# A change to a kernel

A Trainium2 kernel in raw Bass. Each change is traced through the code before it is run; then its result is given, and at the end why.

## The inputs

From the reference program:

~~~python
kernel_name = 'mk_seq_preln_d1_jaxref_r4_7795d9'
~~~

The reference program's inputs, by name, type and shape:

~~~text
L0_attn_x: float32 [16, 512, 256]
L0_attn_mask: int32 [2, 512]
L0_attn_Wq: float32 [256, 256]
L0_attn_Wk: float32 [256, 256]
L0_attn_Wv: float32 [256, 256]
L0_attn_gq: float32 [16]
L0_attn_bq: float32 [16]
L0_attn_gk: float32 [16]
L0_attn_bk: float32 [16]
L0_attn_Wo: float32 [256, 256]
L0_attn_bo: float32 [256]
L0_ffn_w_ln1: float32 [256]
L0_ffn_Wq: float32 [256, 1024]
L0_ffn_Wkva: float32 [256, 64]
L0_ffn_Wkvb: float32 [32, 512]
L0_ffn_Wo: float32 [1024, 256]
L0_ffn_w_ln2: float32 [256]
L0_ffn_Wgate: float32 [256, 8]
L0_ffn_expert_bias: float32 [8]
L0_ffn_Wg: float32 [8, 256, 128]
L0_ffn_Wu: float32 [8, 256, 128]
L0_ffn_Wd: float32 [8, 128, 256]
L0_ffn_sWg: float32 [1, 256, 128]
L0_ffn_sWu: float32 [1, 256, 128]
L0_ffn_sWd: float32 [1, 128, 256]
~~~

## The kernel

This version passes the check below. Parts that the changes do not touch are left out, as marked.

~~~python
from contextlib import ExitStack
import numpy as np
import concourse.bass as bass
from concourse import mybir
F32 = mybir.dt.float32
F32R = mybir.dt.float32r
BF16 = mybir.dt.bfloat16
ALU = mybir.AluOpType
ACT = mybir.ActivationFunctionType
AX = mybir.AxisListType
P = 128
NB, L, C = 16, 512, 256
NT = L // P
KC = C // P
H = 16
D = C // H
HP = 32
G = 4
NG = H // G
M = 1
NM = G // M
SPLITS = 6
SLOTS = 8
SD = SPLITS * D
R = 32
DK = 2 * R
E, I = 8, 128
NE = E + 1
EPS = 1e-5
UNITS = NG * NT
FILLS = 11
CHUNKS = 10
S_RING, ST_RING, PAIRS = 3, 3, 3
FILL_AT = ((0, 1), (2, 3), (4, 5), (6, 7), (8,), (9,), (10,), (), (), ())
BLOCKS = NG * NT * (NT + 1) // 2
ACT_COPIES = tuple(n in (2, 5, 8) for n in range(NT * (NT + 1) // 2))
def acts(n):
    return ACT_COPIES[n % len(ACT_COPIES)]
def act_count(n):
    return sum(acts(i) for i in range(n))
ACT_BLOCKS = act_count(BLOCKS)
DVE_BLOCKS = BLOCKS - ACT_BLOCKS
ORDER = (0, 1, 2, 3)
def tile_of(u):
    return ORDER[u % NT]
def first_block(u):
    return u // NT * NT * (NT + 1) // 2 + sum(j + 1 for j in ORDER[:u % NT])
def fill(f):
    if f == 0:
        return 0, (0, 1, 2, 3)
    if f < 3:
        return 1, (2 * f - 2, 2 * f - 1)
    return (2, (f - 3,)) if f < 7 else (3, (f - 7,))
class Signal:
    def __init__(self, sem, per_batch, before=0):
        self.sem, self.per_batch, self.before = sem, per_batch, before
    def at(self, b, n):
        return b * self.per_batch + (self.before + n)
def build(nc, t):
    ctx = ExitStack()
    with ctx:
        _build(nc, ctx, t)
def _build(nc, ctx, dram):
    base = (nc.sbuf_base + 63) // 64 * 64
    place = [base]
    def at(name, shape, dt, offset):
        return nc.alloc_sbuf_tensor_at(name, shape, dt, offset=offset)
    def size(shape, dt):
        n = 2 if dt == BF16 else 4
        for s in shape[1:]:
            n *= s
        return (n + 63) // 64 * 64
    def new(name, shape, dt):
        x = at(name, shape, dt, place[0])
        place[0] += size(shape, dt)
        return x
    wqkv = new("wqkv", [P, 2, KC, 3 * C], F32R)
    woa = new("woa", [P, 2, KC, C], F32R)
    wq2 = new("wq2", [P, 2, KC, H * DK], F32R)
    wkv = new("wkv", [P, 2, KC, 3 * R], F32R)
    wob = new("wob", [P, 2, NG, C], F32R)
    wgu = new("wgu", [P, 2, NE, KC, 2 * I], F32R)
    wd = new("wd", [P, 2, NE, C], F32R)
    wgate = new("wgate", [P, 2, KC, E], F32R)
    ident = new("ident", [P, P], F32)
    ident16 = new("ident16", [P, P], BF16)
    mask16 = new("mask16", [P, P], BF16)
    maskt16 = new("maskt16", [P, P], BF16)
    cosq = new("cosq", [P, NT, R], F32)
    sinq = new("sinq", [P, NT, R], F32)
    coskt = new("coskt", [P, L], F32)
    gam = new("gam", [P, 2, D], F32)
    bet = new("bet", [P, 2, D], F32)
    bo = new("bo", [P, C], F32)
    ebias = new("ebias", [P, E], F32)
    below = new("below", [P, E, E], F32)
    expo = new("expo", [P, NT], F32)
    stats = new("stats", [P, 3, NT, 6], F32)
    mv = new("mv", [P, 3, NT, 2], F32)
    var = new("var", [P, 3, 2, NT], F32)
    rstd = new("rstd", [P, 3, 2, NT], F32)
    squares = new("squares", [P, NT], F32)
    ssq = new("ssq", [P, 2, 2 * H], F32)
    lnv = new("lnv", [P, 2, 2 * H], F32)
    rq = new("rq", [P, 2, 4, 2 * H], F32)
    negmax = new("negmax", [P, UNITS, G], F32)
    nm1 = new("nm1", [P, NG, G, NT], F32)
    nms = new("nms", [P, 2, 2, G * NT], BF16)
    nmt = new("nmt", [2 * G * NT, 2, P], BF16)
    sums = new("sums", [P, UNITS, G], F32)
    rsum = new("rsum", [P, UNITS, G], F32)
    lg = new("lg", [P, NT, E], F32)
    lmax = new("lmax", [P, NT], F32)
    lsh = new("lsh", [P, NT, E], F32)
    pexp = new("pexp", [P, NT, E], F32)
    cmp1 = new("cmp1", [P, NT, E, E], F32)
    cmp2 = new("cmp2", [P, NT, E, E], F32)
    rank = new("rank", [P, NT, E], F32)
    chosen = new("chosen", [P, NT, E], F32)
    den = new("den", [P, NT], F32)
    rden = new("rden", [P, NT], F32)
    comb = new("comb", [P, NT, E], F32)
    arena = place[0]
    x_in = new("x_in", [P, NT, C], F32)
    x1 = new("x1", [P, NT, C], F32)
    xp = new("xp", [P, NT, C], F32)
    region_x = place[0]
    xn = new("xn", [P, NT, C], F32)
    xth = new("xth", [P, KC, L], F32R)
# ... lines 130 to 186 left out
    scores = ctx.enter_context(nc.psum_tensor("scores", [P, 4, 512], F32))
    bank = [scores[:, i] for i in range(4)]
    bank += [ctx.enter_context(nc.psum_tensor(f"bank{i}", [P, 512], F32))[:, :] for i in range(4, 8)]
    def sem(name):
        return ctx.enter_context(nc.semaphore(name))
# ... lines 192 to 237 left out
    qt_dve = Signal(sem("qt_dve"), 2 * NT)
    s1_psum = Signal(sem("s1_psum"), NG * FILLS)
    max1_ready = Signal(sem("max1_ready"), NG * FILLS)
    nms_ready = Signal(sem("nms_ready"), 2 * NG)
    nmt_psum = Signal(sem("nmt_psum"), NG)
    nmt_copied = Signal(sem("nmt_copied"), NG)
    rows_moved = Signal(sem("rows_moved"), 2 * 16 * NG)
    st1_psum = Signal(sem("st1_psum"), NG * CHUNKS)
# ... lines 246 to 263 left out
    rs1_ready = Signal(sem("rs1_ready"), NG)
    otok_ready = Signal(sem("otok_ready"), NG)
    o1_psum = Signal(sem("o1_psum"), KC)
    o1h_ready = Signal(sem("o1h_ready"), KC)
# ... lines 268 to 287 left out
    DVE_LINKS, POOL_LINKS, ACT_LINKS = 28, 18, 4
    block = ctx.enter_context(nc.Block())
    def settle(eng, passed):
        eng.sem_inc(passed, 1)
    class Chain:
        def __init__(self, eng, semaphore, per_batch):
            self.eng, self.sem, self.per_batch = eng, semaphore, per_batch
            self.b, self.n, self.before = 0, 0, None
        def start(self, b):
            if self.before is None:
                self.before = self.n
            self.b, self.n = b, 0
        def link(self, ins):
            self.n += 1
            ins.then_inc(self.sem, 1)
            self.eng.wait_ge(self.sem, self.b * self.per_batch + ((self.before or 0) + self.n))
        def end(self, last):
            assert self.n == self.per_batch - (self.before if last else 0), (self.n, self.per_batch)
    def block_copied(b, n):
        if acts(n):
            return probt_act.sem, probt_act.at(b, act_count(n + 1))
        return probt_dve.sem, probt_dve.at(b, n + 1 - act_count(n + 1))
    XT = (xth, xtl)
    EARLY = (1, 0, 1, 2)
    KV_STEP = 0
    TOKEN_BANK = (2, 4, 4)
    TERMS = ((0, 0), (0, 1), (1, 0))
    SPLIT = ((r_woa, woa, 0), (r_d, wd, 0), (r_qkv, wqkv, 1), (r_wq2, wq2, 2), (r_kva, wkv, 3), (r_wobf, wob, 4),
             (r_gu, wgu, 5), (r_gate, wgate, 6))
    def flat(x):
        s = [f"d{i}" for i in range(len(x.shape) - 1)]
        return x.rearrange(f"p {' '.join(s)} -> p ({' '.join(s)})")
    n_raw = [0]
    @block.sync
    def _(sp):
        def load(dst, src):
            sp.dma_start(dst, src).then_inc(raw_loaded, 16)
            n_raw[0] += 16
# ... lines 326 to 361 left out
        def move_rows(b):
            for g in range(NG):
                sp.wait_ge(nmt_copied.sem, nmt_copied.at(b, g + 1))
                for part in range(2):
                    row = SD + part
                    sp.dma_start(qkt[row:row + 1, g * G:(g + 1) * G, :].rearrange("o h (j q) -> o (h j) q", j=NT),
                                 nmt[part * G * NT:(part + 1) * G * NT, g % 2]).then_inc(rows_moved.sem, 16)
# ... lines 369 to 387 left out
        def root(b, stage, n, count):
            pool.wait_ge(var_ready.sem, var_ready.at(b, count))
            nc.gpsimd.tensor_tensor(rstd[:, stage, n], var[:, stage, n], expo[:, :], ALU.pow).then_inc(rstd_ready.sem, 1)
        def spread_sums(b):
            for g in range(NG):
                pool.wait_ge(rsum_ready.sem, rsum_ready.at(b, g + 1))
                if g > 0:
                    pool.wait_ge(rsumt_psum.sem, rsumt_psum.at(b, g))
                settle(pool, pool_passed)
                nc.gpsimd.tensor_copy(rexp[:, :, :, :], rsum[:, g * NT:(g + 1) * NT].unsqueeze(3).to_broadcast([P, NT, G, HP])).then_inc(rexp_ready.sem, 1)
                if g == NG - 1:
                    break
                pool.wait_ge(oth_ready.sem, oth_ready.at(b, g + 1))
                nc.gpsimd.tensor_tensor(otl[:, g], onm[:, :], oth[:, g].bitcast(F32), ALU.subtract).then_inc(otl_ready.sem, 1)
# ... lines 402 to 436 left out
                if n == KV_STEP + 1:
                    pool.wait_ge(kv_copied.sem, kv_copied.at(b, 1))
                    chain.link(nc.gpsimd.tensor_tensor(ka[R:2 * R], kf[R:2 * R], coskt[R:2 * R], ALU.mult))
                if n == KV_STEP + 2:
                    chain.link(nc.gpsimd.tensor_tensor(kb[R:2 * R], kf[2 * R:3 * R], coskt[2 * R:3 * R], ALU.mult))
                if n == KV_STEP + 3:
                    nc.gpsimd.tensor_tensor(kf[R:2 * R], ka[R:2 * R], kb[R:2 * R], ALU.add).then_inc(kf_ready.sem, 1)
                    pool.wait_ge(kf_ready.sem, kf_ready.at(b, 1))
                if n == KV_STEP + 6:
                    pool.wait_ge(khh_ready.sem, khh_ready.at(b, 1))
                    chain.link(nc.gpsimd.tensor_tensor(kll[0:DK], kf[0:DK], khh[0:DK].bitcast(F32), ALU.subtract))
                if n == KV_STEP + 7:
                    nc.gpsimd.tensor_tensor(kll[DK:2 * DK], kf[0:DK], khh[0:DK].bitcast(F32), ALU.subtract).then_inc(kll_ready.sem, 1)
                    pool.wait_ge(kll_ready.sem, kll_ready.at(b, 1))
            spread_sums(b)
            root(b, 2, 0, 4)
            if not last:
                root(b + 1, 0, 0, 1)
            chain.end(last)
        with pool.Fori(0, NB - 1) as b:
            sequence(b, last=False)
        sequence(NB - 1, last=True)
    @block.tensor
    def _(pe):
        mm = nc.tensor.matmul
        pe.wait_ge(raw_loaded, n_raw[0])
        for k in range(KC):
            for h in range(H):
                last = mm(bank[k][:, h * R:(h + 1) * R], r_wqt[:, h, k * P:(k + 1) * P], r_kvbt[:, h], start=True, stop=True)
        nc.tensor.transpose(bank[4].bitcast(BF16)[:, 0:P], mask16[:, :], ident16[:, :])
        for g in range(NG):
            for q in range(G):
                h = g * G + q
                last = mm(bank[2 + g // 2][q * R:(q + 1) * R, (g % 2) * C:(g % 2 + 1) * C], r_kvbt[:, h], r_wob[:, h], start=True, stop=True)
        last.then_inc(folded_psum, 1)
        pe.wait_ge(weights_ready, len(SPLIT))
        pe.wait_ge(va_zeroed, 2)
        def transpose_tokens(b, stage):
            for t in range(NT):
                pe.wait_ge(xn_ready.sem, xn_ready.at(b, stage * NT + t + 1))
                for k in range(KC):
                    ins = nc.tensor.transpose(bank[TOKEN_BANK[stage] + k][:, t * P:(t + 1) * P], xn[:, t, k * P:(k + 1) * P], ident[:, :])
                    if t == NT - 1:
                        ins.then_inc(xt_psum.sem, 1)
        def hi_split(b, stage):
            pe.wait_ge(xth_ready.sem, xth_ready.at(b, (stage + 1) * KC))
        def lo_split(b, stage):
            pe.wait_ge(xtl_ready.sem, xtl_ready.at(b, (stage + 1) * KC))
        def project_qk(b, t):
            for m, (x_, w_) in enumerate(TERMS):
                if t == 0 and m == 2:
                    lo_split(b, 0)
                for k in range(KC):
                    ins = mm(bank[t][:, :], XT[x_][:, k, t * P:(t + 1) * P], wqkv[:, w_, k, 0:2 * C],
                             start=m == 0 and k == 0, stop=m == 2 and k == KC - 1)
            ins.then_inc(qk_psum.sem, 1)
        def project_v(b, t):
            if t == 0:
                pe.wait_ge(down_added.sem, down_added.at(b, 0))
            for m, (x_, w_) in enumerate(TERMS):
                for k in range(KC):
                    ins = mm(bank[4 + t][:, 0:C], XT[x_][:, k, t * P:(t + 1) * P], wqkv[:, w_, k, 2 * C:3 * C],
                             start=m == 0 and k == 0, stop=m == 2 and k == KC - 1)
            ins.then_inc(v_psum.sem, 1)
        def transpose_stack(b, t):
            pe.wait_ge(stack_ready.sem, stack_ready.at(b, t + 1))
            if t < 2:
                pe.wait_ge(pad_ready.sem, pad_ready.at(b, 2 * t + 2))
            for quad in range(4):
                n = 4 * t + quad
                if n >= 4:
                    copied = stackt_dve if quad % 2 else stackt_act
                    pe.wait_ge(copied.sem, copied.at(b, (n - 4) // 2 + 1))
                else:
                    pe.wait_ge(v_ready.sem, v_ready.at(b, quad + 1))
                out = bank[4 + quad].bitcast(BF16)
                for i in range(8):
                    ins = nc.tensor.transpose(out[:, i * P:(i + 1) * P],
                                              stk[:, t % 2, quad * 8 + i].rearrange("p s d -> p (s d)"), ident16[:, :])
                ins.then_inc(stackt_psum.sem, 1)
        def score_first(b, g, f):
            j, heads = fill(f)
            n = g * FILLS + f
            keys = (j + 1) * P
            out = bank[n % S_RING]
            if n >= S_RING:
                pe.wait_ge(max1_ready.sem, max1_ready.at(b, n - S_RING + 1))
            for i, q in enumerate(heads):
                h = g * G + q
                mm(out[:, i * keys:(i + 1) * keys], qkt[0:SD, h, j * P:(j + 1) * P], qkt[0:SD, H + h, 0:keys], start=i == 0, stop=False)
            r = len(heads)
            diag = out[:, 0:r * keys].rearrange("p (r k) -> p r k", r=r)[:, :, keys - P:keys]
            mm(diag, ident16[:, :], mask16[:, :].unsqueeze(1).to_broadcast([P, r, P]), start=False, stop=True).then_inc(s1_psum.sem, 1)
        def transpose_max(b, g):
            pe.wait_ge(nms_ready.sem, nms_ready.at(b, 2 * g + 2))
            if g >= 2:
                pe.wait_ge(otok_ready.sem, otok_ready.at(b, g - 1))
            nc.tensor.transpose(bank[7].bitcast(BF16)[0:2 * G * NT, 0:P], nms[:, g % 2].rearrange("p a c -> p (a c)"),
                                ident16[:, :]).then_inc(nmt_psum.sem, 1)
        def score_keys(b, g, c):
            pair, kind = divmod(c, 5)
            m = g * CHUNKS + c
            out = bank[S_RING + m % ST_RING]
            if c == 0:
                pe.wait_ge(rows_moved.sem, rows_moved.at(b, 2 * 16 * (g + 1)))
            if m >= ST_RING:
                pe.wait_ge(exp1_ready.sem, exp1_ready.at(b, m - ST_RING + 1))
            h = g * G + 2 * pair
            blocks = out.rearrange("p (r k) -> p r k", r=NT)
            def keys(h, i):
                return qkt[:, H + h, i * P:(i + 1) * P]
            if kind < 2:
                mm(out[:, :], keys(h + kind, 0), qkt[:, h + kind, :], start=True, stop=False)
                diag = blocks[:, 0:1]
            elif kind < 4:
                mm(out[:, 0:3 * P], keys(h + kind - 2, 1), qkt[:, h + kind - 2, P:L], start=True, stop=False)
                mm(out[:, 3 * P:L], keys(h + kind - 2, 3), qkt[:, h + kind - 2, 3 * P:L], start=False, stop=False)
                diag = blocks[:, 0:4:3]
            else:
                mm(out[:, 0:2 * P], keys(h, 2), qkt[:, h, 2 * P:L], start=True, stop=False)
                mm(out[:, 2 * P:L], keys(h + 1, 2), qkt[:, h + 1, 2 * P:L], start=False, stop=False)
                diag = blocks[:, 0:4:2]
            r = diag.shape[1]
            mm(diag, ident16[:, :], maskt16[:, :].unsqueeze(1).to_broadcast([P, r, P]), start=False, stop=True).then_inc(st1_psum.sem, 1)
        def weigh_first(b, g, i):
            if i == 0:
                pe.wait_ge(exp1_ready.sem, exp1_ready.at(b, (g + 1) * CHUNKS))
                if g > 0:
                    pe.wait_ge(osb1_ready.sem, osb1_ready.at(b, g))
            for q in range(G):
                p = pt1[:, (2 * g + q // 2) % PAIRS]
                e = q % 2
                prob_ = (p[:, e, :], p[:, 2 + e, 0:3 * P], p[:, 4, e * 2 * P:(e + 1) * 2 * P], p[:, 2 + e, 3 * P:L])[i]
                ins = mm(bank[6][q * HP:(q + 1) * HP, i * P:L], va[:, i, g * G + q], prob_, start=i == 0, stop=i == NT - 1)
            if i == NT - 1:
                ins.then_inc(pv1_done.sem, 1)
        def attend_first(b):
            for f in range(FILLS):
                score_first(b, 0, f)
            transpose_max(b, 0)
            for g in range(NG):
                for c in range(CHUNKS):
                    score_keys(b, g, c)
                    if g + 1 < NG:
                        for f in FILL_AT[c]:
                            score_first(b, g + 1, f)
                    if g > 0 and c in (2, 3):
                        weigh_first(b, g - 1, 2 * c - 4)
                        weigh_first(b, g - 1, 2 * c - 3)
                    if g == 3 and c == 2:
                        transpose_tok(b, 0)
                    if g > 0 and c == 6:
                        transpose_out(b, g - 1)
                    if g + 1 < NG and c == 8:
                        transpose_max(b, g + 1)
            for i in range(NT):
                weigh_first(b, NG - 1, i)
            project_first(b, 0)
            transpose_out(b, NG - 1)
            transpose_tok(b, 1)
            project_first(b, 1)
        def score(b, u, part):
            g, j = u // NT, tile_of(u)
            n = (j + 1) * P
            m = max(n, 2 * P)
            for q in range(M * part, M * part + M):
                h = g * G + q
                if u > 0:
                    pe.wait_ge(prob_ready.sem, prob_ready.at(b, (u - 1) * G + q + 1))
                tok = qt[:, h, j * P:(j + 1) * P]
                mm(bank[q][:, 0:m], tok, khh[:, 0:m], start=True, stop=False)
                mm(bank[q][:, 0:m], tok, kll[:, 0:m], start=False, stop=False)
                ins = mm(bank[q][:, n - P:n], ident16[:, :], mask16[:, :], start=False, stop=True)
            ins.then_inc(s_psum.sem, 1)
        def transpose_prob(b, u, blocks):
            if 0 in blocks:
                pe.wait_ge(prob_ready.sem, prob_ready.at(b, (u + 1) * G))
            for i in blocks:
                n = first_block(u) + i
                if n >= 2:
                    pe.wait_ge(*block_copied(b, n - 2))
                for q in range(G):
                    ins = nc.tensor.transpose(bank[4 + n % 2][:, q * P:(q + 1) * P], prob[:, u % 2, q, i * P:(i + 1) * P], ident[:, :])
                ins.then_inc(probt_psum.sem, 1)
        def weigh_values(b, u):
            g, j = u // NT, tile_of(u)
            if u % NT == 0 and g > 0:
                pe.wait_ge(osb_ready.sem, osb_ready.at(b, g))
            for i in range(j + 1):
                pe.wait_ge(*block_copied(b, first_block(u) + i))
                for q in range(G):
                    ins = mm(bank[6][q * HP:(q + 1) * HP, j * P:(j + 1) * P], vb[:, i], probt[:, u % 2, i, q * P:(q + 1) * P],
                             start=i == 0, stop=i == j)
            ins.then_inc(pv_done.sem, 1)
        def transpose_out(b, g):
            pe.wait_ge(osb1_ready.sem, osb1_ready.at(b, g + 1))
            if g < 2:
                pe.wait_ge(nmt_copied.sem, nmt_copied.at(b, g + 2))
            elif g == 2:
                pe.wait_ge(o1l_ready.sem, o1l_ready.at(b, 1))
            else:
                pe.wait_ge(otok_ready.sem, otok_ready.at(b, g))
            for j in range(NT):
                ins = nc.tensor.transpose(bank[7][:, j * P:(j + 1) * P], osb[:, j * P:(j + 1) * P], ident[:, :])
            ins.then_inc(outt_psum.sem, 1)
        def transpose_tok(b, k):
            pe.wait_ge(otok_ready.sem, otok_ready.at(b, 2 * k + 2))
            if k == 0:
                pe.wait_ge(nmt_copied.sem, nmt_copied.at(b, NG))
            for t in range(NT):
                ins = nc.tensor.transpose(bank[7][:, t * P:(t + 1) * P], otok[:, t, k * P:(k + 1) * P], ident[:, :])
            ins.then_inc(o1_psum.sem, 1)
        def project_first(b, k):
            for t in range(NT):
                if t == 0:
                    pe.wait_ge(o1h_ready.sem, o1h_ready.at(b, k + 1))
                    pe.wait_ge(o1l_ready.sem, o1l_ready.at(b, k + 1))
                for m, (x_, w_) in enumerate(TERMS):
                    ins = mm(bank[t][:, 0:C], (o1h, o1l)[x_][:, k, t * P:(t + 1) * P], woa[:, w_, k],
                             start=m == 0 and k == 0, stop=m == 2 and k == KC - 1)
                if k == KC - 1:
                    ins.then_inc(y_psum.sem, 1)
        def transpose_sums(b, g):
            pe.wait_ge(rexp_ready.sem, rexp_ready.at(b, g + 1))
            if g > 0:
                pe.wait_ge(onm_ready.sem, onm_ready.at(b, g))
            for j in range(NT):
                ins = nc.tensor.transpose(bank[7][:, ORDER[j] * P:(ORDER[j] + 1) * P], rexp[:, j].rearrange("p q r -> p (q r)"), ident[:, :])
            ins.then_inc(rsumt_psum.sem, 1)
        def attend(b):
            for part in range(NM):
                score(b, 0, part)
            for u in range(UNITS):
                if u + 1 < UNITS:
                    for part in range(NM):
                        score(b, u + 1, part)
                early = EARLY[tile_of(u)]
                transpose_prob(b, u, range(early))
                if u > 0:
                    weigh_values(b, u - 1)
                    if u % NT == 0:
                        transpose_sums(b, u // NT - 1)
                transpose_prob(b, u, range(early, tile_of(u) + 1))
            transpose_sums(b, NG - 1)
            weigh_values(b, UNITS - 1)
            project_out(b, range(NG - 2))
            project_out(b, range(NG - 2, NG))
        def project_out(b, groups):
            for t in range(NT):
                for g in groups:
                    if t == 0:
                        pe.wait_ge(oth_ready.sem, oth_ready.at(b, g + 1))
                        pe.wait_ge(otl_ready.sem, otl_ready.at(b, g + 1))
                    for m, (x_, w_) in enumerate(TERMS):
                        ins = mm(bank[t][:, 0:C], (oth, otl)[x_][:, g, t * P:(t + 1) * P], wob[:, w_, g],
                                 start=m == 0 and g == 0, stop=m == 2 and g == NG - 1)
                if g == NG - 1:
                    ins.then_inc(y_psum.sem, 1)
        def project_kv(b):
            for m, (x_, w_) in enumerate(TERMS):
                for k in range(KC):
                    ins = mm(bank[6][0:3 * R, :], wkv[:, w_, k], XT[x_][:, k], start=m == 0 and k == 0, stop=m == 2 and k == KC - 1)
            ins.then_inc(kv_psum.sem, 1)
        def project_q(b, n):
            t, w = divmod(n, 2)
            if n >= 4:
                pe.wait_ge(nope_ready.sem, nope_ready.at(b, n - 3))
                pe.wait_ge(rot_ready.sem, rot_ready.at(b, n - 3))
            for m, (x_, w_) in enumerate(TERMS):
                if n == 0 and m == 2:
                    lo_split(b, 1)
                for k in range(KC):
                    ins = mm(bank[n % 4][:, :], XT[x_][:, k, t * P:(t + 1) * P], wq2[:, w_, k, w * 512:(w + 1) * 512],
                             start=m == 0 and k == 0, stop=m == 2 and k == KC - 1)
            ins.then_inc(q_psum.sem, 1)
        def transpose_q(b, n):
            pe.wait_ge(qh_ready.sem, qh_ready.at(b, n + 1))
            pe.wait_ge(ql_ready.sem, ql_ready.at(b, n + 1))
            for r in range(2):
                m = 2 * n + r
                if m >= 3:
                    copied = qt_dve if (m - 3) % 2 else qt_act
                    pe.wait_ge(copied.sem, copied.at(b, (m - 3) // 2 + 1))
                for i in range(4):
                    ins = nc.tensor.transpose(bank[(4, 5, 7)[m % 3]][:, i * P:(i + 1) * P],
                                              stq[:, n % 2, 4 * r + i].rearrange("p s d -> p (s d)").bitcast(F32), ident[:, :])
                ins.then_inc(qt_psum.sem, 1)
        def gate_up(b, e):
            s = e % 2
            if e == 1:
                pe.wait_ge(logits_ready.sem, logits_ready.at(b, 1))
            if e >= 2:
                pe.wait_ge(hid_ready.sem, hid_ready.at(b, e - 1))
            for w in range(2):
                for m, (x_, w_) in enumerate(TERMS):
                    for k in range(KC):
                        ins = mm(bank[2 * s + w][:, :], wgu[:, w_, e, k, w * I:(w + 1) * I], XT[x_][:, k],
                                 start=m == 0 and k == 0, stop=m == 2 and k == KC - 1)
            ins.then_inc(gate_up_psum.sem, 1)
        def down(b, e):
            s = e % 2
            pe.wait_ge(hidh_ready.sem, hidh_ready.at(b, e + 1))
            pe.wait_ge(hidl_ready.sem, hidl_ready.at(b, e + 1))
            if e >= 2:
                pe.wait_ge(down_added.sem, down_added.at(b, e - 1))
            for t in range(NT):
                for m, (x_, w_) in enumerate(TERMS):
                    ins = mm(bank[4 + 2 * s + t // 2][:, (t % 2) * C:(t % 2 + 1) * C], (hidh, hidl)[x_][:, s, t * P:(t + 1) * P],
                             wd[:, w_, e], start=m == 0, stop=m == 2)
                if t % 2:
                    ins.then_inc(down_psum.sem, 1)
        def sequence(b, last):
# ... lines 749 to 782 left out
            for m, (x_, w_) in enumerate(TERMS):
                if m == 2:
                    lo_split(b, 2)
                for k in range(KC):
                    ins = mm(bank[3][0:E, :], wgate[:, w_, k], XT[x_][:, k], start=m == 0 and k == 0, stop=m == 2 and k == KC - 1)
            ins.then_inc(gatet_psum.sem, 1)
            pe.wait_ge(gatet_copied.sem, gatet_copied.at(b, 1))
# ... lines 790 to 794 left out
            for e in range(NE):
                if e + 1 < NE:
                    gate_up(b, e + 1)
                elif not last:
                    transpose_tokens(b + 1, 0)
                down(b, e)
# ... lines 801 to 805 left out
    def _(act):
        chain = Chain(act, act_link, ACT_LINKS)
        def copy(out, in_, **k):
            return nc.scalar.activation(out, in_, ACT.Copy, **k)
# ... lines 810 to 815 left out
        def split_tokens(b, stage):
            for k in range(KC):
                act.wait_ge(xt_psum.sem, xt_psum.at(b, stage * KC + k + 1))
                copy(xth[:, k], bank[TOKEN_BANK[stage] + k][:, :]).then_inc(xth_ready.sem, 1)
        def copy_stack(b, t):
            for quad in (0, 2):
                act.wait_ge(stackt_psum.sem, stackt_psum.at(b, 4 * t + quad + 1))
                copy(qkt[:, quad * 8:(quad + 1) * 8, t * P:(t + 1) * P],
                     bank[4 + quad].bitcast(BF16).rearrange("p (h t) -> p h t", h=8)).then_inc(stackt_act.sem, 1)
        def exp_first(b, g, c):
            m = g * CHUNKS + c
            pair = 2 * g + c // 5
            act.wait_ge(st1_psum.sem, st1_psum.at(b, m + 1))
            if pair >= PAIRS:
                act.wait_ge(pv1_done.sem, pv1_done.at(b, (pair - PAIRS) // 2 + 1))
            nc.scalar.activation(pt1[:, pair % PAIRS, c % 5], bank[S_RING + m % ST_RING][:, :], ACT.Exp).then_inc(exp1_ready.sem, 1)
        def copy_out_first(b, g):
            act.wait_ge(pv1_done.sem, pv1_done.at(b, g + 1))
            if g > 0:
                act.wait_ge(outt_psum.sem, outt_psum.at(b, g))
            copy(osb[:, :], bank[6][:, :]).then_inc(osb1_ready.sem, 1)
        def attend_first(b):
            for g in range(NG):
                for c in range(CHUNKS):
                    exp_first(b, g, c)
                    if g > 0 and c == 4:
                        copy_out_first(b, g - 1)
                    if g == 3 and c == 2:
                        split_first(b, 0)
            copy_out_first(b, NG - 1)
            split_first(b, 1)
        def exps(b, u, part):
            j = tile_of(u)
            n = (j + 1) * P
            act.wait_ge(negmax_ready.sem, negmax_ready.at(b, u * NM + part + 1))
            if u >= 2:
                act.wait_ge(probt_psum.sem, probt_psum.at(b, first_block(u - 1)))
            for q in range(M * part, M * part + M):
                nc.scalar.activation(prob[:, u % 2, q, 0:n], bank[q][:, 0:n], ACT.Exp, bias=negmax[:, u, q:q + 1],
                                     accum_out=sums[:, u, q:q + 1]).then_inc(prob_ready.sem, 1)
        def copy_block(b, u, i):
            n = first_block(u) + i
            act.wait_ge(probt_psum.sem, probt_psum.at(b, n + 1))
            if u >= 2:
                act.wait_ge(pv_done.sem, pv_done.at(b, u - 1))
            copy(probt[:, u % 2, i], bank[4 + n % 2][:, :]).then_inc(probt_act.sem, 1)
        def copy_out(b, g):
            act.wait_ge(pv_done.sem, pv_done.at(b, (g + 1) * NT))
            if g > 0:
                act.wait_ge(onm_ready.sem, onm_ready.at(b, g))
            copy(osb[:, :], bank[6][:, :]).then_inc(osb_ready.sem, 1)
        def split_first(b, k):
            act.wait_ge(o1_psum.sem, o1_psum.at(b, k + 1))
            copy(o1h[:, k], bank[7][:, :]).then_inc(o1h_ready.sem, 1)
        def split_out(b, g):
            act.wait_ge(onm_ready.sem, onm_ready.at(b, g + 1))
            copy(oth[:, g], onm[:, :]).then_inc(oth_ready.sem, 1)
        def attend(b):
            for u in range(UNITS + 1):
                mine = []
                if u < UNITS:
                    for part in range(NM // 2):
                        exps(b, u, part)
                if u % NT == 1 and u > NT:
                    copy_out(b, u // NT - 1)
                if 0 < u <= UNITS:
# ... lines 882 to 885 left out
                for i in mine:
                    copy_block(b, u - 1, i)
                if u % NT == 2 and u > NT:
                    split_out(b, u // NT - 1)
            copy_out(b, NG - 1)
# ... lines 891 to 969 left out
                act.wait_ge(hid_ready.sem, hid_ready.at(b, e + 1))
                if e >= 2:
                    act.wait_ge(down_psum.sem, down_psum.at(b, 2 * (e - 1)))
                copy(hidh[:, s], hid[:, s]).then_inc(hidh_ready.sem, 1)
            if not last:
                split_tokens(b + 1, 0)
            act.preload_act_table_set("natural_log_exp_and_others")
            chain.end(last)
        split_tokens(0, 0)
        with act.Fori(0, NB - 1) as b:
            sequence(b, last=False)
        sequence(NB - 1, last=True)
    @block.vector
    def _(dve):
        chain = Chain(dve, dve_link, DVE_LINKS)
        tt, ts, stt = nc.vector.tensor_tensor, nc.vector.tensor_scalar, nc.vector.scalar_tensor_tensor
        def scale(*ins):
            ins[-1].then_inc(scaled, 1)
        dve.wait_ge(raw_loaded, n_raw[0])
        nc.vector.reduce_sum(r_sum[:, :, :], r_qkv[:, :, 0:2 * C].rearrange("p k (h d) -> p k h d", d=D), axis=AX.X).then_inc(centred, 1)
        dve.wait_ge(centred, 1)
        ts(r_sum[:, :, :], r_sum[:, :, :], 1.0 / D, None, ALU.mult).then_inc(centred, 1)
        dve.wait_ge(centred, 2)
        for k in range(KC):
            v = r_qkv[:, k, 0:2 * C].rearrange("p (h d) -> p h d", d=D)
            ins = tt(v, v, r_sum[:, k].unsqueeze(2).to_broadcast([P, 2 * H, D]), ALU.subtract)
        scale(ins)
        dve.wait_ge(folded_psum, 1)
        nc.vector.tensor_copy(maskt16[:, :], bank[4].bitcast(BF16)[:, 0:P])
        for k in range(KC):
            gain = r_ln[:, 0, k:k + 1]
            ts(r_wq2[:, k, :, 0:R], bank[k].rearrange("p (h r) -> p h r", h=H), gain, DK ** -0.5, ALU.mult, ALU.mult)
            ins = ts(r_wq2[:, k, :, R:DK], r_wqr[:, k], gain, DK ** -0.5, ALU.mult, ALU.mult)
        scale(ins)
        for k in range(KC):
            ins = ts(r_kva[:, k, 0:DK], r_kva[:, k, 0:DK], r_ln[:, 0, k:k + 1], None, ALU.mult)
        ins.then_inc(centred, 1)
        dve.wait_ge(centred, 3)
        ts(r_kva[:, :, DK:DK + R:2], r_kva[:, :, R + 1:DK:2], -1.0, None, ALU.mult)
        scale(nc.vector.tensor_copy(r_kva[:, :, DK + 1:DK + R:2], r_kva[:, :, R:DK:2]))
        for g in range(NG):
            ins = nc.vector.tensor_copy(r_wobf[:, g], bank[2 + g // 2][:, (g % 2) * C:(g % 2 + 1) * C])
        scale(ins)
        for k in range(KC):
            ins = ts(r_gu[:, :, k], r_gu[:, :, k], r_ln[:, 1, k:k + 1], None, ALU.mult)
        scale(ins)
        for k in range(KC):
            ins = ts(r_gate[:, k], r_gate[:, k], r_ln[:, 1, k:k + 1], None, ALU.mult)
        scale(ins)
        for n, (raw, w, _) in enumerate(SPLIT):
            dve.wait_ge(hi_ready, n + 1)
            raw_ = raw[tuple([slice(None)] * len(raw.shape))]
            tt(flat(w[:, 1]), flat(raw_), flat(w[:, 0]).bitcast(F32), ALU.subtract).then_inc(weights_ready, 1)
        def tile_stats(stage, src, t):
            return nc.vector.bn_stats(stats[:, stage, t], src[:, t])
        def moments(stage, last):
            chain.link(last)
            settle(dve, dve_passed)
            for t in range(NT):
                ins = nc.vector.bn_aggr(mv[:, stage, t], stats[:, stage, t])
            chain.link(ins)
        def split_tokens(b, stage):
            for k in range(KC):
                dve.wait_ge(xth_ready.sem, xth_ready.at(b, stage * KC + k + 1))
                tt(xtl[:, k], bank[TOKEN_BANK[stage] + k][:, :], xth[:, k].bitcast(F32), ALU.subtract).then_inc(xtl_ready.sem, 1)
        def copy_stack(b, t):
            for quad in (1, 3):
                dve.wait_ge(stackt_psum.sem, stackt_psum.at(b, 4 * t + quad + 1))
                nc.vector.tensor_copy(qkt[:, quad * 8:(quad + 1) * 8, t * P:(t + 1) * P],
                                      bank[4 + quad].bitcast(BF16).rearrange("p (h t) -> p h t", h=8)).then_inc(stackt_dve.sem, 1)
        def copy_q(b, n):
            m = 2 * n + 1
            dve.wait_ge(qt_psum.sem, qt_psum.at(b, m + 1))
            nc.vector.tensor_copy(qt[:, 4 * (m % 4):4 * (m % 4) + 4, (m // 4) * P:(m // 4 + 1) * P],
                                  bank[(4, 5, 7)[m % 3]].rearrange("p (h t) -> p h t", h=4)).then_inc(qt_dve.sem, 1)
        def max_first(b, g, f):
            j, heads = fill(f)
            n = g * FILLS + f
            r, keys = len(heads), (j + 1) * P
            dve.wait_ge(s1_psum.sem, s1_psum.at(b, n + 1))
            nc.vector.tensor_reduce(nm1[:, g, heads[0]:heads[0] + r, j], bank[n % S_RING][:, 0:r * keys].rearrange("p (r k) -> p r k", r=r),
                                    axis=AX.X, op=ALU.max, negate=True).then_inc(max1_ready.sem, 1)
        def split_max(b, g):
            dve.wait_ge(max1_ready.sem, max1_ready.at(b, (g + 1) * FILLS))
            both = nms[:, g % 2]
            full = nm1[:, g].rearrange("p h j -> p (h j)")
            nc.vector.tensor_copy(both[:, 0], full).then_inc(nms_ready.sem, 1)
            dve.wait_ge(nms_ready.sem, nms_ready.at(b, 2 * g + 1))
            tt(both[:, 1], full, both[:, 0], ALU.subtract).then_inc(nms_ready.sem, 1)
        def copy_max(b, g):
            dve.wait_ge(nmt_psum.sem, nmt_psum.at(b, g + 1))
            if g >= 2:
                dve.wait_ge(rows_moved.sem, rows_moved.at(b, 2 * 16 * (g - 1)))
            nc.vector.tensor_copy(nmt[:, g % 2], bank[7].bitcast(BF16)[0:2 * G * NT, 0:P]).then_inc(nmt_copied.sem, 1)
        def attend_first(b):
            for g in range(NG + 1):
                if g < NG:
                    for f in range(FILLS):
                        max_first(b, g, f)
                    split_max(b, g)
                if g == NG:
                    low_first(b, 0)
                if g >= 2:
                    normalise_first(b, g - 2)
                if g < NG:
                    copy_max(b, g)
            normalise_first(b, NG - 1)
            low_first(b, 1)
        def maxima(b, u, part):
            n = (tile_of(u) + 1) * P
            dve.wait_ge(s_psum.sem, s_psum.at(b, u * NM + part + 1))
            nc.vector.tensor_reduce(negmax[:, u, M * part:M * part + M], scores[:, M * part:M * part + M, 0:n], axis=AX.X,
                                    op=ALU.max, negate=True).then_inc(negmax_ready.sem, 1)
        def copy_block(b, u, i):
            n = first_block(u) + i
            dve.wait_ge(probt_psum.sem, probt_psum.at(b, n + 1))
            if u >= 2:
                dve.wait_ge(pv_done.sem, pv_done.at(b, u - 1))
            nc.vector.tensor_copy(probt[:, u % 2, i], bank[4 + n % 2][:, :]).then_inc(probt_dve.sem, 1)
        def invert_sums(b, g):
            dve.wait_ge(prob_ready.sem, prob_ready.at(b, (g + 1) * NT * G))
            nc.vector.reciprocal(rsum[:, g * NT:(g + 1) * NT], sums[:, g * NT:(g + 1) * NT]).then_inc(rsum_ready.sem, 1)
        def normalise_first(b, g):
            dve.wait_ge(outt_psum.sem, outt_psum.at(b, g + 1))
            out = bank[7].rearrange("p (t h d) -> p t h d", t=NT, h=G)
            nc.vector.reciprocal(rs1[:, :, :], out[:, :, :, D]).then_inc(rs1_ready.sem, 1)
            dve.wait_ge(rs1_ready.sem, rs1_ready.at(b, g + 1))
            tt(otok[:, :, g * G * D:(g + 1) * G * D].rearrange("p t (h d) -> p t h d", h=G), out[:, :, :, 0:D],
               rs1[:, :, :].unsqueeze(3).to_broadcast([P, NT, G, D]), ALU.mult).then_inc(otok_ready.sem, 1)
        def low_first(b, k):
            dve.wait_ge(o1h_ready.sem, o1h_ready.at(b, k + 1))
            tt(o1l[:, k], bank[7][:, :], o1h[:, k].bitcast(F32), ALU.subtract).then_inc(o1l_ready.sem, 1)
        def normalise_out(b, g):
            dve.wait_ge(rsumt_psum.sem, rsumt_psum.at(b, g + 1))
            dve.wait_ge(osb_ready.sem, osb_ready.at(b, g + 1))
            if g > 0:
                dve.wait_ge(otl_ready.sem, otl_ready.at(b, g))
            tt(onm[:, :], bank[7][:, :], osb[:, :], ALU.mult).then_inc(onm_ready.sem, 1)
        def attend(b):
            for u in range(UNITS + 1):
                if u < UNITS:
                    for part in range(NM):
                        maxima(b, u, part)
                mine = []
                if u > 0:
                    mine = [i for i in range(tile_of(u - 1) + 1) if not acts(first_block(u - 1) + i)]
                if u > 0 and u % NT == 0:
                    invert_sums(b, u // NT - 1)
                for i in mine:
                    copy_block(b, u - 1, i)
                if u % NT == 1 and u > NT:
                    normalise_out(b, u // NT - 1)
            normalise_out(b, NG - 1)
            dve.wait_ge(oth_ready.sem, oth_ready.at(b, NG))
            tt(otl[:, NG - 1], onm[:, :], oth[:, NG - 1].bitcast(F32), ALU.subtract).then_inc(otl_ready.sem, 1)
        def add_out(b, a, to, residual):
            for t in range(NT + 1):
                if t < NT:
                    dve.wait_ge(y_psum.sem, y_psum.at(b, a * NT + t + 1))
                    tt(to[:, t], bank[t][:, 0:C], residual[:, t], ALU.add).then_inc(y_added.sem, 1)
                if a == 0 and t > 0:
                    dve.wait_ge(y_added.sem, y_added.at(b, t))
                    ins = tile_stats(1, to, t - 1)
            if a == 0:
                moments(1, ins)
        def first_stats(b, t):
            if t == 0:
                dve.wait_ge(x_loaded.sem, x_loaded.at(b, 16))
            return tile_stats(0, x_in, t)
        def first_variance(b, ins):
            moments(0, ins)
            ts(var[:, 0, 0], mv[:, 0, :, 1], EPS, None, ALU.add).then_inc(var_ready.sem, 1)
        def first_norm(b, t):
            if t == 0:
                dve.wait_ge(rstd_ready.sem, rstd_ready.at(b, 1))
            ts(xn[:, t], x_in[:, t], mv[:, 0, t, 0:1], rstd[:, 0, 0, t:t + 1], ALU.subtract, ALU.mult).then_inc(xn_ready.sem, 1)
        def sequence(b, last):
            chain.start(b)
            for step in range(NT + 3):
                t = step
                if t < NT:
                    s = t % 2
                    dve.wait_ge(sq_ready.sem, sq_ready.at(b, t + 1))
                    chain.link(nc.vector.reduce_sum(ssq[:, s], sq[:, s].rearrange("p (h d) -> p h d", d=D), axis=AX.X))
                    ts(ssq[:, s], ssq[:, s], 1.0 / D, EPS, ALU.mult, ALU.add).then_inc(ssq_ready.sem, 1)
                t = step - 1
                if 0 <= t < NT:
                    s = t % 2
                    dve.wait_ge(rq_ready.sem, rq_ready.at(b, t + 1))
                    tt(qn[:, s].rearrange("p (h d) -> p h d", d=D), bank[t].rearrange("p (h d) -> p h d", d=D),
                       rq[:, s, 3].unsqueeze(2).to_broadcast([P, 2 * H, D]), ALU.mult).then_inc(qn_ready.sem, 1)
                if t == 0:
                    v = qn[:, s].rearrange("p (w h d) -> p w h d", w=2, h=H)
                    dve.wait_ge(qn_ready.sem, qn_ready.at(b, 1))
                    chain.link(tt(v, v, gam[:, :, :].unsqueeze(2).to_broadcast([P, 2, H, D]), ALU.mult))
                    tt(v, v, bet[:, :, :].unsqueeze(2).to_broadcast([P, 2, H, D]), ALU.add).then_inc(qhat_ready.sem, 1)
                t = step - 2
                if 0 <= t < NT:
                    s = t % 2
                    dve.wait_ge(part1_ready.sem, part1_ready.at(b, t + 1))
                    rv = res1[:, s].rearrange("p (h d) -> p h d", d=D)
# ... lines 1171 to 1232 left out
            FIRST = 2
# ... lines 1234 to 1277 left out
def kernel(**inputs):
# ... lines 1279 to 1308 left out
    for name, v in arrays.items():
        dram[name] = nc.dram_tensor(f"in_{name}", v.shape, mybir.dt.from_np(v.dtype), kind="ExternalInput").ap()
    dram["x"] = dram["x_rows"].rearrange("(n l) c -> n l c", l=L)
    dram["out"] = nc.dram_tensor("out_rows", (NB * L, C), F32, kind="ExternalOutput").ap()
# ... lines 1313 to 1316 left out
~~~

## The check

Each version is built for the chip and then run in the instruction-level simulator with its race detector on. The run must end, and the outputs must be finite and agree with the reference within bounds. A version can fail by a data race, a semaphore race, a deadlock, NaN or inf, wrong values, a read of memory that it has not written, or a refusal by the build. The simulator fills memory that was never written with NaN and refuses most reads of bytes that still belong to an earlier tile. The race detector takes semaphore waits and drains, with what follows from them, as order. Queue order serves between TensorE's matmuls and transposes, except in the row-tile case below; on another engine it does not order a compute instruction's write after an earlier compute instruction's read, whatever the distance. It also counts as data races, when nothing orders them, two engines on one PSUM bank and 32-partition quadrant, reads included; two matmuls from different row tiles of one tiling mode into one bank and quadrant; and two Pool instructions in which different Q7 cores both read or both write the same 16 partitions, the cores being counted from each operand's start partition. A wait on an engine's compute instruction covers its earlier compute instructions. Most reads of SBUF or PSUM bytes last written under another tensor's name are refused, padding included.

## Change 1, to the kernel above

~~~diff
--- before.py
+++ after.py
@@ -31,7 +31,8 @@
 FILLS = 11
 CHUNKS = 10
 S_RING, ST_RING, PAIRS = 3, 3, 3
-FILL_AT = ((0, 1), (2, 3), (4, 5), (6, 7), (8,), (9,), (10,), (), (), ())
+AHEAD = 6
+FILL_AT = (1, 1, 1, 1, 1, 2, 1, 1, 1, 1)
 BLOCKS = NG * NT * (NT + 1) // 2
 ACT_COPIES = tuple(n in (2, 5, 8) for n in range(NT * (NT + 1) // 2))
 def acts(n):
@@ -529,8 +530,10 @@
             mm(diag, ident16[:, :], mask16[:, :].unsqueeze(1).to_broadcast([P, r, P]), start=False, stop=True).then_inc(s1_psum.sem, 1)
         def transpose_max(b, g):
             pe.wait_ge(nms_ready.sem, nms_ready.at(b, 2 * g + 2))
-            if g >= 2:
-                pe.wait_ge(otok_ready.sem, otok_ready.at(b, g - 1))
+            if g == NG - 1:
+                pe.wait_ge(otok_ready.sem, otok_ready.at(b, 1))
+            elif g > 0:
+                pe.wait_ge(nmt_copied.sem, nmt_copied.at(b, g))
             nc.tensor.transpose(bank[7].bitcast(BF16)[0:2 * G * NT, 0:P], nms[:, g % 2].rearrange("p a c -> p (a c)"),
                                 ident16[:, :]).then_inc(nmt_psum.sem, 1)
         def score_keys(b, g, c):
@@ -571,24 +574,26 @@
             if i == NT - 1:
                 ins.then_inc(pv1_done.sem, 1)
         def attend_first(b):
-            for f in range(FILLS):
-                score_first(b, 0, f)
-            transpose_max(b, 0)
+            ahead = FILLS + AHEAD
+            for n in range(ahead):
+                score_first(b, *divmod(n, FILLS))
+                if n == FILLS + 2:
+                    transpose_max(b, 0)
             for g in range(NG):
                 for c in range(CHUNKS):
                     score_keys(b, g, c)
-                    if g + 1 < NG:
-                        for f in FILL_AT[c]:
-                            score_first(b, g + 1, f)
+                    for n in range(ahead, min(ahead + FILL_AT[c], NG * FILLS)):
+                        score_first(b, *divmod(n, FILLS))
+                    ahead += FILL_AT[c]
+                    if g == NG - 1 and c == 1:
+                        transpose_tok(b, 0)
                     if g > 0 and c in (2, 3):
                         weigh_first(b, g - 1, 2 * c - 4)
                         weigh_first(b, g - 1, 2 * c - 3)
-                    if g == 3 and c == 2:
-                        transpose_tok(b, 0)
-                    if g > 0 and c == 6:
+                    if g + 1 < NG and c == 6:
+                        transpose_max(b, g + 1)
+                    if g > 0 and c == 8:
                         transpose_out(b, g - 1)
-                    if g + 1 < NG and c == 8:
-                        transpose_max(b, g + 1)
             for i in range(NT):
                 weigh_first(b, NG - 1, i)
             project_first(b, 0)
@@ -631,7 +636,7 @@
         def transpose_out(b, g):
             pe.wait_ge(osb1_ready.sem, osb1_ready.at(b, g + 1))
             if g < 2:
-                pe.wait_ge(nmt_copied.sem, nmt_copied.at(b, g + 2))
+                pe.wait_ge(nmt_copied.sem, nmt_copied.at(b, g + 3))
             elif g == 2:
                 pe.wait_ge(o1l_ready.sem, o1l_ready.at(b, 1))
             else:
@@ -1062,17 +1067,19 @@
                 dve.wait_ge(rows_moved.sem, rows_moved.at(b, 2 * 16 * (g - 1)))
             nc.vector.tensor_copy(nmt[:, g % 2], bank[7].bitcast(BF16)[0:2 * G * NT, 0:P]).then_inc(nmt_copied.sem, 1)
         def attend_first(b):
-            for g in range(NG + 1):
-                if g < NG:
-                    for f in range(FILLS):
-                        max_first(b, g, f)
+            for n in range(NG * FILLS):
+                g, f = divmod(n, FILLS)
+                max_first(b, g, f)
+                if f == FILLS - 1:
                     split_max(b, g)
-                if g == NG:
-                    low_first(b, 0)
-                if g >= 2:
-                    normalise_first(b, g - 2)
-                if g < NG:
-                    copy_max(b, g)
+                if f == 2 and g > 0:
+                    copy_max(b, g - 1)
+                if f == 4 and g == NG - 1:
+                    normalise_first(b, 0)
+            copy_max(b, NG - 1)
+            normalise_first(b, 1)
+            low_first(b, 0)
+            normalise_first(b, 2)
             normalise_first(b, NG - 1)
             low_first(b, 1)
         def maxima(b, u, part):
~~~

### Trace

1. The hunks, in order.
   - Constants: `AHEAD = 6` is added and `FILL_AT` becomes ten counts instead of ten tuples.
   - `transpose_max` (PE, bank 7): the wait on `otok_ready` g-1 for g >= 2 becomes `otok_ready` 1 for g = 3 and `nmt_copied` g for g = 1, 2.
   - PE `attend_first`: fills are numbered 0..43, 17 run before the first chunk, `transpose_max(0)` follows fill 13, later `transpose_max` sits at c = 6, `transpose_out` at c = 8, `transpose_tok(0)` at c = 1 of g = 3.
   - `transpose_out`, g < 2: `nmt_copied` g+2 becomes g+3.
   - DVE `attend_first`: one loop of 44 maxima, `copy_max(g-1)` after f = 2 of group g, `normalise_first(0)` after fill 37, then a tail.

2. Fill counts. `FILL_AT` sums to 1+1+1+1+1+2+1+1+1+1 = 11. `ahead` is 17, 28, 39, 50 at the starts of g = 0..3. In g = 0 the chunks issue 17, 18, 19, 20, 21, (22, 23), 24, 25, 26, 27. In g = 1 they issue 28..32, (33, 34), 35, 36, 37, 38. In g = 2, c = 0..4 issue 39..43, and `min(..., NG * FILLS)` empties the rest. Each of 0..43 is issued once, in order, matching the order of `max_first`, so `s1_psum` and `max1_ready` keep their counts. `divmod(n, FILLS)` inverts `n = g * FILLS + f`.

3. Score ring, banks 0-2. Fill n waits `max1_ready` n-2, the count reached by the maximum of n-3 on the same bank. Fill 13 waits for 11, fill 16 for 14. Does going ahead meet an unwritten `qkt`? Groups 0 and 1 are heads 0-7, lying in quad 0 for queries and quad 2 for keys, the same copies that the first 11 fills need. Groups 2 and 3 use quads 1 and 3, copied by DVE before its maxima, and their fills wait on those maxima. The waits in `sequence` before the call are partly left out, but no new quad is read before a maximum has been waited for. The DMA writes rows 96 and 97 of `qkt`, and fills read rows 0:96. This closes.

4. Can the DVE stall at `copy_max` while the PE needs a later maximum? `copy_max(0)` follows maximum 13 and waits `nmt_psum` 1. PE issues fill 13, which needs 11 maxima, then `transpose_max(0)`, needing `nms_ready` 2 from `split_max(0)` after maximum 10. It is met. Next, `copy_max(1)` follows maximum 24; PE has fill 24 at c = 6 of g = 0 and `transpose_max(1)` directly after, needing `split_max(1)` after maximum 21. `copy_max(2)` follows maximum 35; PE issues 35 at c = 6 of g = 1, then `transpose_max(2)`, needing maximum 32. `copy_max(3)` follows 43; `transpose_max(3)` is at c = 6 of g = 2, after fill 43 at c = 4. No cycle.

5. `normalise_first(0)` follows maximum 37 and waits `outt_psum` 1. PE issues fill 37 at c = 8 of g = 1, then `transpose_out(0)`, which waits `osb1_ready` 1 and `nmt_copied` 3. The copy into `nmt` is `copy_max(2)`, after maximum 35, earlier on DVE. `osb1_ready` 1 comes from ACT after `exp_first(1, 4)`, with `pv1_done` 1 from `weigh_first(0, 3)` at c = 3. Fill 38 follows at c = 9 and needs only 36 maxima. Fill 41 needs 39, which DVE reaches once `outt_psum` 1 has arrived. No cycle.

6. Rows. `score_keys(g, 0)` waits `rows_moved` 32(g+1), needing `nmt_copied` g+1. The copies above happen in chunk 6 or the preamble of the preceding group, so each is available. Could two groups' DMAs share the semaphore in flight, filling each other's counts? The Trainium skill (DMA: Bandwidth & Descriptors) warns that only a full count per in-flight DMA means landed data. Group 1's move needs `transpose_max(1)`, at c = 6 of g = 0, after PE has passed 32. Group 2's follows 64, group 3's follows 96. Only one group's pair is in flight at a time, and each wait is for the full pair. `copy_max(2)` waits 32 and `copy_max(3)` waits 64 before reusing `nmt[g % 2]`. This closes.

7. Bank 7, in PE order: max 0, max 1, max 2, out 0, max 3, out 1, tok 0, out 2, out 3, tok 1.
   - max 0 waits `nms_ready` 2, after the DVE copy of quad 3 from bank 7.
   - max 1 and max 2 wait `nmt_copied` 1 and 2, the readers of the previous contents.
   - out 0 waits `nmt_copied` 3.
   - max 3 waits `otok_ready` 1, covering both DVE reads in `normalise_first(0)`.
   - out 1 waits `nmt_copied` 4.
   - tok 0 waits `otok_ready` 2.
   - out 2 waits `o1l_ready` 1; `low_first` itself waited `o1h_ready` 1, so the ACT read is covered too.
   - out 3 waits `otok_ready` 3, and tok 1 waits `otok_ready` 4.
   Every overwrite follows the last reader, so the PSUM collision described by the Trainium skill's PSUM page has no opening here.

8. Tail of DVE: `copy_max(3)`, `normalise_first(1)`, `low_first(0)`, `normalise_first(2)`, `normalise_first(3)`, `low_first(1)`. `normalise_first(1)` needs out 1 at c = 8 of g = 2, which needs `copy_max(3)`, already past, and `osb1_ready` 2 from ACT after `exp_first(2, 4)`. `low_first(0)` needs ACT `split_first(0)` after `exp_first(3, 2)`, hence chunk (3, 2) and tok 0 at c = 1 of g = 3; tok 0 needs `otok_ready` 2, already done. `normalise_first(2)` needs out 2 at c = 8 of g = 3, needing `o1l_ready` 1 and `osb1_ready` 3. ACT reaches that copy after c = 4. The rest runs in PE order after the loop, with `copy_out_first(3)` ahead of `split_first(1)` on ACT. It drains.

9. Same-engine reuse on DVE, where queue order does not protect a write after a read. `rs1`: `normalise_first(1)` rewrites it after the multiply of `normalise_first(0)`. DVE has waited `nmt_psum` 4, and PE issued that transpose only after `otok_ready` 1, so the multiply is ordered. For groups 2 and 3 the chain is `outt_psum` 3 and 4, behind PE waits on `otok_ready` 2 and 3. `nms`: `split_max(2)` overwrites slot 0, last read by `split_max(0)` and transpose 0; `copy_max(0)` waited `nmt_psum` 1, which followed `nms_ready` 2. `split_max(3)` against slot 1 is covered by `nmt_psum` 2 in `copy_max(1)`.

10. `osb` and later banks. ACT still waits `outt_psum` g before overwriting `osb`. `project_first(0)` writes banks 0-3: `o1l_ready` 1 covers all maxima because `low_first(0)` follows them, and bank 3's last exponential (m = 39) is covered by `exp1_ready` 40 in `weigh_first(3, 0)`. `otok` columns 0:128 read by tok 0 are groups 0 and 1, ready at count 2. No operand or shape is new, so the build has nothing new to refuse.

11. No fault remains. The riskiest access is `transpose_max(3)` overwriting bank 7 after the moved `transpose_out(0)`; `pe.wait_ge(otok_ready.sem, otok_ready.at(b, 1))` closes it, and the same wait orders `rs1`. The forecast is a pass; what is left of the risk lies in the unprinted parts of `sequence`.

Verdict before the run: it passes the check (chance of passing: 93 in 100).

### Result

The version passed the check.

## Why change 1 passed

A near version deadlocked:

~~~text
DeadlockException: Deadlock detected!
simulate(): machine quiescent with 9 timeline(s) still parked — deadlock:
  Core 0: PE waits for DVE, DVE waits for PE.
  The program has branches, so an instruction said to be still to come may never run.
  Core 0: PE is stuck at I-1227 (Matmult, kernel.py:535): otok_ready (Sem173) is 0 and must be >= 1. DVE I-6726 (TensorTensor, kernel.py:1102) would add 1, but comes 7 instructions after I-8391, where DVE is stuck; 7 more instructions would add to it.
[cut]
~~~

From that version to this one:

~~~diff
--- before.py
+++ after.py
@@ -531,6 +531,8 @@
         def transpose_max(b, g):
             pe.wait_ge(nms_ready.sem, nms_ready.at(b, 2 * g + 2))
-            if g >= 2:
-                pe.wait_ge(otok_ready.sem, otok_ready.at(b, g - 1))
+            if g == NG - 1:
+                pe.wait_ge(otok_ready.sem, otok_ready.at(b, 1))
+            elif g > 0:
+                pe.wait_ge(nmt_copied.sem, nmt_copied.at(b, g))
             nc.tensor.transpose(bank[7].bitcast(BF16)[0:2 * G * NT, 0:P], nms[:, g % 2].rearrange("p a c -> p (a c)"),
                                 ident16[:, :]).then_inc(nmt_psum.sem, 1)
@@ -635,5 +637,5 @@
             pe.wait_ge(osb1_ready.sem, osb1_ready.at(b, g + 1))
             if g < 2:
-                pe.wait_ge(nmt_copied.sem, nmt_copied.at(b, g + 2))
+                pe.wait_ge(nmt_copied.sem, nmt_copied.at(b, g + 3))
             elif g == 2:
                 pe.wait_ge(o1l_ready.sem, o1l_ready.at(b, 1))
~~~

The easiest place to break was the order around bank 7. Change 1 moves `transpose_max(b, g + 1)` to `c == 6` and `transpose_out(b, g - 1)` to `c == 8`, so on the PE max 2 comes before out 0.

The near version kept `pe.wait_ge(otok_ready.sem, otok_ready.at(b, g - 1))` for g >= 2. For g = 2 that asks for `otok_ready` 1, matching the message: value 0, must be >= 1. The only source of the first increment is `normalise_first(b, 0)`. It needs `outt_psum` 1 from out 0, queued on the PE behind the stuck max 2. On the DVE it also comes after `copy_max(b, 2)`, which needs `nmt_psum` 3 from max 2. The DVE's parked wait is likely that one; the message does not print its line.

Here max 2 waits `nmt_copied` 2. `copy_max(b, 1)` gives it after maximum 24, without needing out 0. That copy is the last reader of bank 7 before max 2, so the wait also suffices as protection. Only g = 3 waits for `otok_ready` 1, because out 0 then precedes it and `normalise_first(b, 0)` is bank 7's last reader. The old g = 3 wait for 2 would need out 1, also later in PE order (not run).

The rule comes from the code: an in-order engine must not wait for an increment that depends on its own later instruction.

The trace in hindsight. The forecast was right. Step 4 decided it: it follows `transpose_max(2)` to maximum 32 and finds no cycle, with step 5 clearing `normalise_first(0)`. Step 7 supplies the `nmt_copied` 2 wait and the last reader it covers. The trace names max 3 as riskiest, while the near version's run stopped on the wait of max 2; both have closing lines in the trace. The order of the stack copies before the call, used in steps 3 and 7, rests on `sequence`, which is partly left out. The pass settles for the simulator the doubts on cycles, bank 7, `rs1` and `nms` reuse. It says nothing about the chip.

To carry over. When transposes that share one PSUM bank are reordered on the PE, recompute each wait from the new last reader of the bank, and check that the awaited increment does not depend on a transpose now later in the same queue.
